# A change to a kernel

A Trainium2 kernel in Tile. Each change is traced through the code before it is run; then its result is given, and at the end why.

## The inputs

From the reference program:

~~~python
kernel_name = 'mk_sandwich_d2_jaxref_r8_b8f403'
~~~

The reference program's inputs, by name, type and shape:

~~~text
L0_attn_x: float32 [4, 1024, 128]
L0_attn_W_in: float32 [512, 128]
L0_attn_conv_w: float32 [256, 1, 3]
L0_attn_conv_b: float32 [256]
L0_attn_W_xproj: float32 [40, 256]
L0_attn_W_dt: float32 [256, 8]
L0_attn_b_dt: float32 [256]
L0_attn_A_log: float32 [256, 16]
L0_attn_D: float32 [256]
L0_attn_W_out: float32 [128, 256]
L0_ffn_gate_w: float32 [8, 128]
L0_ffn_W1: float32 [8, 128, 512]
L0_ffn_b1: float32 [8, 512]
L0_ffn_W2: float32 [8, 512, 128]
L0_ffn_b2: float32 [8, 128]
L0_ffn_sW1: float32 [128, 512]
L0_ffn_sb1: float32 [512]
L0_ffn_sW2: float32 [512, 128]
L0_ffn_sb2: float32 [128]
L1_attn_Wq: float32 [128, 512]
L1_attn_Wkv: float32 [128, 1024]
L1_attn_Wout: float32 [512, 128]
L1_attn_lambda_q1: float32 [32]
L1_attn_lambda_k1: float32 [32]
L1_attn_lambda_q2: float32 [32]
L1_attn_lambda_k2: float32 [32]
L1_attn_gamma: float32 [64]
L1_ffn_ln1_w: float32 [128]
L1_ffn_ln1_b: float32 [128]
L1_ffn_ln2_w: float32 [128]
L1_ffn_ln2_b: float32 [128]
L1_ffn_smha_sim: float32 [128, 8]
L1_ffn_smha_gates: float32 [8]
L1_ffn_q_proj: float32 [8, 128, 128]
L1_ffn_k_proj: float32 [8, 128, 128]
L1_ffn_v_proj: float32 [8, 128, 128]
L1_ffn_o_proj: float32 [8, 128, 128]
L1_ffn_moe_sim: float32 [128, 8]
L1_ffn_moe_gates: float32 [8]
L1_ffn_w1: float32 [8, 128, 128]
L1_ffn_w2: float32 [8, 128, 128]
~~~

## The kernel

This version passes the check below. Parts that the changes do not touch are left out, as marked.

~~~python
import math
from contextlib import ExitStack
import concourse.bass as bass
import concourse.tile as tile
from concourse import mybir
from concourse._compat import with_exitstack
from concourse.masks import make_causal_mask, make_identity
F32 = mybir.dt.float32
AF = mybir.ActivationFunctionType
ALU = mybir.AluOpType
AX = mybir.AxisListType
PSUM = bass.MemoryType.PSUM
DRAM = bass.MemoryType.DRAM
P = 128
B, T, C = 4, 1024, 128
NB = T // P
HALF = 512
# ... lines 18 to 20 left out
E, FF = 8, 512
NK = FF // P
H, HD = 8, 32
LAMBDA_INIT = 0.8 - 0.6 * math.exp(-0.3 * 1)
RMS_EPS = 1e-8
LAG = 3
QG = 2
V_CW, V_CB, V_BDT, V_D, V_A = 0, 3, 4, 5, 6
NV = V_A + NS
def bc(ap, shape):
    return ap.unsqueeze(len(shape) - 1).to_broadcast(shape)
@with_exitstack
def model_kernel(ctx: ExitStack, tc: tile.TileContext, a: dict, out: bass.AP):
    nc = tc.nc
    const = ctx.enter_context(tc.tile_pool(name="const", bufs=1))
    small = ctx.enter_context(tc.tile_pool(name="small", bufs=3))
    x_d = a["x"].rearrange("b (n p) c -> b p n c", p=P)
    out_d = out.rearrange("b (n p) c -> b p n c", p=P)
    xs = [const.tile([P, NB, C], F32, name=f"x{b}") for b in range(B)]
# ... lines 40 to 61 left out
    ident = const.tile([P, P], F32, name="ident")
    make_identity(nc, ident)
    eps = const.tile([P, 1], F32, name="eps")
    nc.vector.memset(eps, LN_EPS)
    before = const.tile([P, E, E], F32, name="before")
# ... lines 67 to 69 left out
    def ln_stats(src, n):
        st = small.tile([P, NB, 6], F32, name="ln_st")
        mv = small.tile([P, NB, 2], F32, name="ln_mv")
# ... lines 73 to 77 left out
        rs = small.tile([P, NB], F32, name="ln_rs")
        nc.vector.reciprocal(rs[:, 0:n], sd[:, 0:n])
        return mv, rs
    def layernorm(dst, src, n):
        mv, rs = ln_stats(src, n)
        for i in range(n):
            nc.vector.tensor_scalar(
                dst[:, i, :], src[:, i, :], mv[:, i, 0:1], rs[:, i : i + 1], ALU.subtract, ALU.mult
            )
    def add_layernorm(dst, src, n, pool):
        y = pool.tile([P, n, C], F32, name="ln_y")
        layernorm(y, src, n)
        nc.vector.tensor_tensor(dst, dst, y, ALU.add)
    def transpose_blocks(dst, src, n, pool, tag):
        for g in range(0, n, 4):
            ps = pool.tile([P, HALF], F32, name="tr_ps", tag=tag)
            m = min(4, n - g)
            for i in range(m):
                nc.tensor.transpose(ps[:, i * P : (i + 1) * P], src[:, g + i, :], ident)
            nc.scalar.copy(dst[:, g * P : (g + m) * P], ps[:, 0 : m * P])
# ... lines 98 to 122 left out
    f1 = tc.alloc_tile_pool(name="f1", bufs=1, side="right")
    f2 = tc.alloc_tile_pool(name="f2", bufs=2, side="right")
    with ExitStack() as ph:
        ps = ph.enter_context(tc.tile_pool(name="l0_ps", bufs=2, space=PSUM))
        ps_y = ph.enter_context(tc.tile_pool(name="m_psy", bufs=1, space=PSUM))
        ps_h = ph.enter_context(tc.tile_pool(name="f_psh", bufs=2, space=PSUM))
        ps_e = ph.enter_context(tc.tile_pool(name="f_pse", bufs=1, space=PSUM))
        ps_s = ph.enter_context(tc.tile_pool(name="m_pss", bufs=1, space=PSUM))
# ... lines 131 to 136 left out
        def mamba(p1, p2, p3):
            xnTs = {}
            def front(b, h):
                if h == 0:
                    xn = p1.tile([P, NB, C], F32, name="m_xn")
# ... lines 142 to 145 left out
                    transpose_blocks(xnTs[b][:, 1 : T + 1], xn, NB, ps, "l0")
                xnT, t0 = xnTs[b], h * HALF
                uc = p2.tile([P, 2, HALF], F32, name="m_uc")
                zs = p2.tile([P, 2, HALF], F32, name="m_zs")
                for j in range(2):
                    pp = ps.tile([P, HALF], F32, name="m_pp", tag="l0")
                    for k in range(3):
                        nc.tensor.matmul(
                            pp, w_u[:, k, j * P : (j + 1) * P], xnT[:, t0 + k : t0 + k + HALF], start=k == 0, stop=k == 2
                        )
                    pin(nc.scalar.activation(uc[:, j, :], pp, AF.Silu, bias=vec[:, j, V_CB : V_CB + 1]))
                for j in range(2):
                    pp = ps.tile([P, HALF], F32, name="m_pp", tag="l0")
                    nc.tensor.matmul(
                        pp, w_in[:, DE + j * P : DE + (j + 1) * P], xnT[:, t0 + 1 : t0 + 1 + HALF], start=True, stop=True
                    )
                    pin(nc.scalar.activation(zs[:, j, :], pp, AF.Silu))
                proj = p2.tile([NPROJ, HALF], F32, name="m_proj")
                pp = ps.tile([P, HALF], F32, name="m_pp", tag="l0")
                for j in range(2):
                    nc.tensor.matmul(pp[0:NPROJ, :], w_x[:, j, :], uc[:, j, :], start=j == 0, stop=j == 1)
                nc.scalar.copy(proj, pp[0:NPROJ, :])
                bc_d = dr.tile([NPROJ, HALF], F32, name="m_bcd")
                nc.sync.dma_start(bc_d, proj)
                delta = p2.tile([P, 2, HALF], F32, name="m_delta")
                du = p2.tile([P, 2, HALF], F32, name="m_du")
# ... lines 172 to 174 left out
                for j in range(2):
                    bdt = vec[:, j, V_BDT : V_BDT + 1]
                    pp = ps.tile([P, HALF], F32, name="m_pp", tag="l0")
                    nc.tensor.matmul(pp, w_dt[:, j * P : (j + 1) * P], proj[0:DTR, :], start=True, stop=True)
                    nc.scalar.activation(ex[:, j, :], pp, AF.Abs, bias=bdt)
                    nc.vector.tensor_scalar(delta[:, j, :], pp, bdt, 0.0, ALU.add, ALU.max)
                pin(nc.scalar.activation(ex, ex, AF.Exp, scale=-1.0))
                pin(nc.scalar.activation(lg, ex, AF.Ln, bias=1.0))
                nc.gpsimd.tensor_scalar(ro, ex, 1.0, -1.0, ALU.add, ALU.add)
                nc.gpsimd.tensor_tensor(ex, ex, ro, ALU.subtract)
                nc.vector.tensor_tensor(delta, delta, lg, ALU.add)
                nc.vector.tensor_tensor(delta, delta, ex, ALU.add)
                nc.vector.tensor_tensor(du, delta, uc, ALU.mult)
                return uc, zs, bc_d, delta, du
            ready = front(0, 0)
            yield 30
            for g in range(2 * B):
                b, h = g // 2, g % 2
                uc, zs, bc_d, delta, du = ready
                if h == 0:
                    state = p2.tile([P, 2, NS], F32, name="m_state")
                y_ps = [ps_y.tile([P, HALF], F32, name=f"m_y{j}") for j in range(2)]
                for n in range(NS):
# ... lines 198 to 201 left out
                    for j in range(2):
                        da = p3.tile([P, HALF], F32, name="m_da", bufs=6)
                        pin(nc.scalar.activation(da, delta[:, j, :], AF.Exp, scale=neg_a[:, j, n : n + 1]))
                        hb = p3.tile([P, HALF], F32, name="m_hb", bufs=6)
                        nc.gpsimd.tensor_tensor(hb, du[:, j, :], bt, ALU.mult)
                        hh = ps_s.tile([P, HALF], F32, name="m_hh")
                        nc.vector.tensor_tensor_scan(
                            hh, da, hb, 0.0 if h == 0 else state[:, j, n : n + 1], ALU.mult, ALU.add
                        )
                        if h == 0:
                            nc.vector.tensor_copy(state[:, j, n : n + 1], hh[:, HALF - 1 : HALF])
                        nc.vector.tensor_tensor(hb, hh, ct, ALU.mult)
                        nc.tensor.matmul(y_ps[j], ident, hb, start=n == 0, stop=n == NS - 1)
                    yield 5.2
                    if n == NS - 7 and g + 1 < 2 * B:
                        ready = front((g + 1) // 2, (g + 1) % 2)
                        yield 8
                y = uc
                for j in range(2):
                    nc.vector.scalar_tensor_tensor(
                        y[:, j, :], uc[:, j, :], vec[:, j, V_D : V_D + 1], y_ps[j], ALU.mult, ALU.add
                    )
                nc.vector.tensor_tensor(y, y, zs, ALU.mult)
                po = ps.tile([P, 4, C], F32, name="m_po", tag="l0")
# ... lines 226 to 232 stand in the diff
            xn = f2.tile([P, 4, C], F32, name="f_xn")
            layernorm(xn, xh, 4)
            xnT = f2.tile([P, HALF], F32, name="f_xnT")
            transpose_blocks(xnT, xn, 4, ps, "l0")
            lg = ps.tile([P, 4, E], F32, name="f_lg", tag="l0")
            for i in range(4):
                nc.tensor.matmul(lg[:, i, :], xnT[:, i * P : (i + 1) * P], gate_w, start=True, stop=True)
            mx = f1.tile([P, 4], F32, name="f_mx")
            nc.vector.tensor_reduce(mx, lg, AX.X, ALU.max)
            pr = f1.tile([P, 4, E], F32, name="f_pr")
            nc.vector.tensor_tensor(pr, lg, bc(mx, [P, 4, E]), ALU.subtract)
            pin(nc.scalar.activation(pr, pr, AF.Exp))
            s2 = f1.tile([P, 4, E], F32, name="f_s2")
            top2(s2, pr, 4, f1)
            nc.vector.tensor_tensor(pr, pr, s2, ALU.mult)
            comb = f1.tile([P, 4, E + 1], F32, name="f_comb")
            nc.vector.memset(comb[:, :, E : E + 1], 1.0)
            normalized(comb[:, :, 0:E], pr, 4, f1)
            combT = f2.tile([E + 1, HALF], F32, name="f_combT")
            tp = ps.tile([P, HALF], F32, name="f_ct", tag="l0")
            for i in range(4):
                nc.tensor.transpose(tp[0 : E + 1, i * P : (i + 1) * P], comb[:, i, :], ident)
            nc.scalar.copy(combT, tp[0 : E + 1, :])
            cb_d = dr.tile([E, HALF], F32, name="f_cbd")
            nc.sync.dma_start(cb_d, combT[0:E, :])
            yield 10
            def up(e):
                ht = f2.tile([P, NK, HALF], F32, name="f_ht")
                for k in range(NK):
                    hp = ps_h.tile([P, HALF], F32, name="f_hp")
                    nc.tensor.matmul(hp, w1[:, e, k * P : (k + 1) * P], xnT, start=True, stop=True)
                    i = e * NK + k
                    pin(nc.scalar.activation(ht[:, k, :], hp, AF.Gelu, bias=b1[:, i : i + 1]))
# ... lines 266 to 268 left out
            ht = up(E)
            for i, e in enumerate(order):
                nxt = up(order[i + 1]) if e < E - 1 or e == E else None
                yp = ps_e.tile([P, HALF], F32, name="f_yp")
                if e == E:
                    nc.tensor.matmul(yp, b2, combT, start=True, stop=False)
                for k in range(NK):
                    nc.tensor.matmul(yp, w2[:, e, k, :], ht[:, k, :], start=k == 0 and e < E, stop=k == NK - 1)
                if e == E:
                    nc.scalar.copy(acc, yp)
                else:
                    cb = f2.tile([P, HALF], F32, name="f_cb")
                    nc.sync.dma_start(cb, cb_d[e, :].partition_broadcast(P))
                    nc.vector.tensor_tensor(cb, yp, cb, ALU.mult)
                    nc.gpsimd.tensor_tensor(acc, acc, cb, ALU.add)
                ht = nxt
                yield 10
# ... lines 286 to 292 stand in the diff
                if running is None and ready:
                    running = experts(*ready.pop(0))
                    at_f = max(at_f, at_m)
                if running is not None and at_f <= at_m:
                    took = next(running, None)
                    if took is None:
                        running = None
                    else:
                        at_f += took
                    continue
                took = next(m, "end")
                if took == "end":
                    break
                if took is None:
                    ready.append(halves.pop(0))
                else:
                    at_m += took
            return running, ready
        halves = [(b, h) for b in range(B) for h in range(2)]
# ... lines 312 to 316 left out
        wb = ctx.enter_context(tc.tile_pool(name="wb", bufs=1, reuse_waits="tile"))
        w_q = load(wb, "w_q", [P, 2 * H * HD], a["w_q"], nc.sync)
        w_kv = load(wb, "w_kv", [P, 4 * H * HD], a["w_kv"], nc.sync)
        w_out = load(wb, "w_out", [P, 4, C], a["w_out"].rearrange("(k p) c -> p k c", p=P), nc.sync)
        lams = load(wb, "lams", [P, 4, HD], a["lams"].partition_broadcast(P).rearrange("p (k d) -> p k d", k=4), nc.sync)
        gam = load(wb, "gam", [P, 1], a["gam"].unsqueeze(1), nc.sync)
        lnw = load(wb, "lnw", [P, 4, C], a["lnw"].partition_broadcast(P).rearrange("p (k d) -> p k d", k=4), nc.sync)
        sims = load(wb, "sims", [P, 2 * E], a["sims"], nc.sync)
        gates = load(wb, "gates", [P, 2 * E], a["gates"].partition_broadcast(P), nc.sync)
        ew = {}
        for nm in ("q_proj", "k_proj", "v_proj", "o_proj", "e_w1", "e_w2"):
            ew[nm] = load(wb, nm, [P, E, P], a[nm].rearrange("e c h -> c e h"), nc.sync)
        for _ in running or ():
            pass
        for bh in ready:
            for _ in experts(*bh):
                pass
    f2.release()
    f1.release()
    wa.release()
    with ExitStack() as ph:
        p1 = ph.enter_context(tc.tile_pool(name="d1", bufs=1))
        p2 = ph.enter_context(tc.tile_pool(name="d2", bufs=2))
# ... lines 340 to 345 stand in the diff
        nc.vector.tensor_reduce(le, lm, AX.X, ALU.add)
        nc.scalar.activation(le, le, AF.Exp)
        nlam = p1.tile([P, 1], F32, name="d_nlam")
        nc.vector.tensor_tensor(nlam, le[:, 1:2], le[:, 0:1], ALU.subtract)
# ... lines 350 to 386 stand in the diff
                                g = slice((2 * s + c) * HD, (2 * s + c + 1) * HD)
                                if nm == "q":
# ... lines 389 to 517 stand in the diff
        ps = ph.enter_context(tc.tile_pool(name="r_ps", bufs=3, space=PSUM))
        ps_y = ph.enter_context(tc.tile_pool(name="r_psy", bufs=1, space=PSUM))
        ps_2 = ph.enter_context(tc.tile_pool(name="r_ps2", bufs=2, space=PSUM))
        causal = p1.tile([P, P], F32, name="causal")
        make_causal_mask(nc, causal, mask_val=-3.0e38)
        ones = p1.tile([P, P], F32, name="ones")
        nc.vector.memset(ones, 1.0)
        sq = p1.tile([P, 2 * E], F32, name="r_sq")
        nc.vector.tensor_tensor(sq, sims, sims, ALU.mult)
        cs = ps.tile([P, 2 * E], F32, name="r_cs", tag="rps")
        nc.tensor.matmul(cs, ones, sq, start=True, stop=True)
        nc.scalar.activation(sq, cs, AF.Sqrt)
        nc.vector.tensor_scalar_max(sq, sq, 1e-12)
        rq = p1.tile([P, 2 * E], F32, name="r_rq")
        nc.vector.reciprocal(rq, sq)
        simn = p1.tile([P, 2 * E], F32, name="r_simn")
        nc.vector.tensor_tensor(simn, sims, rq, ALU.mult)
        nc.scalar.activation(gates, gates, AF.Sigmoid)
        sel4 = p1.tile([P, E, P], F32, name="sel4")
        for g in range(4):
            rows = slice(g * 32, (g + 1) * 32)
            nc.vector.tensor_copy(sel4[rows, :, :], bc(ident[rows, g * 32 : g * 32 + E], [32, E, P]))
        def spread_rows(w, nm, bufs):
            wT = p1.tile([P, T], F32, name=nm, bufs=bufs)
            for g in range(2):
                tp = ps.tile([P, HALF], F32, name="r_tw", tag="rps")
                for i in range(4):
                    nc.tensor.transpose(tp[:, i * P : (i + 1) * P], w[:, g * 4 + i, :, :].rearrange("p a c -> p (a c)"), ident)
                nc.scalar.copy(wT[:, g * HALF : (g + 1) * HALF], tp)
            return wT
        def spread(wT, e, h):
            out = ps_2.tile([P, 2, HALF], F32, name="r_bp", tag="rps2")
            for j in range(2):
                g = (e % 4 + j) * 32
                nc.tensor.matmul(
                    out[:, j, :],
                    sel4[g : g + 32, e + j, :],
                    wT[g : g + 32, h * HALF : (h + 1) * HALF],
                    start=True,
                    stop=True,
                )
            return out
        def weighted(src, wT, h, nm):
            ts = [p1.tile([P, 4, HALF], F32, name=nm, bufs=2) for _ in range(2)]
            for e in range(0, E, 2):
                bp = spread(wT, e, h)
                nc.vector.tensor_tensor(
                    ts[e // 4][:, e % 4 : e % 4 + 2, :], bp, src.unsqueeze(1).to_broadcast([P, 2, HALF]), ALU.mult
                )
            return ts
        def affine(t, k):
            for o, op in ((0, ALU.mult), (1, ALU.add)):
                w = lnw[:, k + o, :].unsqueeze(1).to_broadcast([P, NB, C])
                nc.vector.tensor_tensor(t, t, w, op)
        def gating(rw, nT, n, k):
            sq = p2.tile([P, NB, C], F32, name="g_sq", tag="r_pt")
            nc.scalar.activation(sq, n, AF.Square)
            nn = p1.tile([P, NB], F32, name="g_nn")
            nc.vector.tensor_reduce(nn, sq, AX.X, ALU.add)
            nc.scalar.activation(nn, nn, AF.Sqrt)
            nc.vector.tensor_scalar_max(nn, nn, 1e-12)
            rn = p1.tile([P, NB], F32, name="g_rn")
            nc.vector.reciprocal(rn, nn)
            lp = ps.tile([P, NB, E], F32, name="g_lp", tag="rps")
# ... lines 582 to 584 left out
            nc.vector.tensor_tensor(l, lp, bc(rn, [P, NB, E]), ALU.mult)
            nc.vector.tensor_tensor(l, l, gates[:, k * E : (k + 1) * E].unsqueeze(1).to_broadcast([P, NB, E]), ALU.subtract)
# ... lines 587 to 589 left out
            nc.vector.tensor_reduce(no, on, AX.X, ALU.max)
# ... lines 591 to 593 left out
            nc.vector.tensor_tensor(t2, t2, bc(no, [P, NB, E]), ALU.mult)
            nc.vector.tensor_tensor(on, on, t2, ALU.max)
            nc.vector.tensor_scalar_max(l, l, 0.0)
            nc.scalar.activation(l, l, AF.Exp)
# ... lines 598 to 604 left out
        def batch(b):
# ... lines 606 to 617 left out
            wT = spread_rows(rw, "r_wT", 2)
            yield 11
            qkv = {nm: p1.tile([P, T], F32, name=f"r_{nm}", bufs=1 if nm == "v_proj" else 2) for nm in ("q_proj", "k_proj", "v_proj")}
            for h in range(2):
                cols = slice(h * HALF, (h + 1) * HALF)
                ns = weighted(nT[:, cols], wT, h, "r_ns")
                yield 3
                for nm in ("q_proj", "k_proj", "v_proj"):
                    pp = ps.tile([P, HALF], F32, name="r_pp", tag="rps")
                    for e in range(E):
                        nc.tensor.matmul(pp, ew[nm][:, e, :], ns[e // 4][:, e % 4, :], start=e == 0, stop=e == E - 1)
                    nc.scalar.copy(qkv[nm][:, cols], pp)
                    yield 7
            q, k = qkv["q_proj"], qkv["k_proj"]
            v = p1.tile([P, NB * P], F32, name="r_v", bufs=2)
            transpose_blocks(v, qkv["v_proj"].rearrange("p (n c) -> p n c", c=P), NB, ps, "rps")
            yield 2
            hs = xin
            se = p1.tile([P, NB], F32, name="r_se")
            ri = p1.tile([P, NB], F32, name="r_ri")
            for h in range(2):
                pT = p1.tile([P, NB, 4, P], F32, name="r_pT")
                for qb in range(h * 4, h * 4 + 4):
                    nk = (qb + 1) * P
                    sp = ps_2.tile([P, T], F32, name="r_sp", tag="rps2")
                    for c in range(0, nk, HALF):
                        cols = slice(c, min(c + HALF, nk))
                        nc.tensor.matmul(sp[:, cols], q[:, qb * P : nk], k[:, cols], start=True, stop=True)
                    nc.vector.tensor_tensor(sp[:, qb * P : nk], sp[:, qb * P : nk], causal, ALU.add)
                    m = small.tile([P, 1], F32, name="r_m")
                    nc.vector.tensor_reduce(m, sp[:, 0:nk], AX.X, ALU.max)
                    nc.vector.tensor_scalar_mul(m, m, -SC)
                    pt = p2.tile([P, T], F32, name="r_pt")
                    nc.scalar.activation(pt[:, 0:nk], sp[:, 0:nk], AF.Exp, bias=m, scale=SC, accum_out=se[:, qb : qb + 1])
                    tp = ps_2.tile([P, NB, P], F32, name="r_tp", tag="rps2")
                    for kb in range(qb + 1):
                        nc.tensor.transpose(tp[:, kb, :], pt[:, kb * P : (kb + 1) * P], ident)
                    nc.scalar.copy(pT[:, 0 : qb + 1, qb - h * 4, :], tp[:, 0 : qb + 1, :])
                    yield 3 + qb * 0.5
                op = ps.tile([P, 4, P], F32, name="r_op", tag="rps")
                for kb in range(h * 4 + 4):
                    lo = max(0, kb - h * 4)
                    nc.tensor.matmul(
                        op[:, lo:, :], v[:, kb * P : (kb + 1) * P], pT[:, kb, lo:, :], start=kb == 0, stop=kb == h * 4 + 3
                    )
                oT = p1.tile([P, HALF], F32, name="r_oT", tag="r_half")
                nc.scalar.copy(oT, op.rearrange("p a c -> p (a c)"))
                nc.vector.reciprocal(ri[:, h * 4 : h * 4 + 4], se[:, h * 4 : h * 4 + 4])
                yield 5
                as_ = weighted(oT, wT, h, "r_as")
                yield 3
                for i in range(4):
                    po = ps.tile([P, C], F32, name="r_po", tag="rps")
                    for e in range(E):
                        nc.tensor.matmul(po, as_[e // 4][:, e % 4, i * P : (i + 1) * P], ew["o_proj"][:, e, :], start=e == 0, stop=e == E - 1)
                    n = h * 4 + i
                    nc.vector.scalar_tensor_tensor(hs[:, n, :], po, ri[:, n : n + 1], xin[:, n, :], ALU.mult, ALU.add)
                    yield 2.5
            n2 = p1.tile([P, NB, C], F32, name="r_n", bufs=2)
            layernorm(n2, hs, NB)
            affine(n2, 2)
            yield 6
            nT = p1.tile([P, T], F32, name="r_nT", bufs=2)
            transpose_blocks(nT, n2, NB, ps, "rps")
            yield 3
            gating(rw, nT, n2, 1)
            wT = spread_rows(rw, "r_wT2", 1)
            yield 11
            for h in range(2):
                cols = slice(h * HALF, (h + 1) * HALF)
                yp = ps_y.tile([P, HALF], F32, name="r_yp")
                def up(e):
                    it = p2.tile([P, 2, HALF], F32, name="r_it")
                    for j in range(2):
                        ip = ps.tile([P, HALF], F32, name="r_ip", tag="rps")
                        nc.tensor.matmul(ip, ew["e_w1"][:, e + j, :], nT[:, cols], start=True, stop=True)
                        nc.scalar.activation(it[:, j, :], ip, AF.Gelu)
                    nc.vector.tensor_tensor(it, it, spread(wT, e, h), ALU.mult)
                    return it
                it = up(0)
                for e in range(0, E, 2):
                    nxt = up(e + 2) if e < E - 2 else None
                    for j in range(2):
                        nc.tensor.matmul(yp, ew["e_w2"][:, e + j, :], it[:, j, :], start=e + j == 0, stop=e + j == E - 1)
                    it = nxt
                    yield 4
                yT = p1.tile([P, 4, P], F32, name="r_yT", tag="r_half")
                nc.vector.tensor_copy(yT.rearrange("p a c -> p (a c)"), yp)
                tp = ps.tile([P, 4, C], F32, name="r_tp2", tag="rps")
                for i in range(4):
# ... lines 708 to 714 stand in the diff
        waiting = list(range(B))
        streams = [[0.0, batch(waiting.pop(0))], [float(LEAD), batch(waiting.pop(0))]]
        while streams:
            st = min(streams, key=lambda x: x[0])
            took = next(st[1], None)
            if took is not None:
                st[0] += took
            elif waiting:
                st[1] = batch(waiting.pop(0))
            else:
                streams.remove(st)
def kernel(**inputs):
    import numpy as np
    import concourse.bacc as bacc
    from concourse.bass_utils import run_bass_kernel_spmd as run
    def L0(n):
# ... lines 731 to 735 left out
    arrays = {
        "x": L0("attn_x"),
        "w_in": L0("attn_W_in").T,
# ... lines 739 to 748 left out
        "conv": L0("attn_conv_w")[:, 0, :].T.reshape(-1),
        "w_x": np.concatenate([w_x[nb:], w_x[:nb]], axis=0).T,
        "w_dt": L0("attn_W_dt").T,
        "w_o": L0("attn_W_out").T,
        "gate_w": L0("ffn_gate_w").T,
        "w1": L0("ffn_W1"),
        "sw1": L0("ffn_sW1"),
        "b1": np.concatenate([L0("ffn_b1"), L0("ffn_sb1")[None]], axis=0).reshape(-1, P).T,
# ... lines 757 to 760 left out
        "w_kv": L1("attn_Wkv"),
        "w_out": L1("attn_Wout"),
# ... lines 763 to 780 left out
    res = nc.dram_tensor("out_dram", (B, T, C), F32, kind="ExternalOutput").ap()
# ... lines 782 to 785 left out
~~~

## The check

Each version is built for the chip and then run in the instruction-level simulator with its race detector on. The run must end, and the outputs must be finite and agree with the reference within bounds. A version can fail by a data race, a semaphore race, a deadlock, NaN or inf, wrong values, a read of memory that it has not written, or a refusal by the build. The simulator fills memory that was never written with NaN and refuses most reads of bytes that still belong to an earlier tile. Tile gives a tile its slot at its first write; tiles of one tag take their slots in the order in which the code first writes them, while other ready work may be reordered; a deadlock over slots is found when the kernel is built.

## Change 1, to the kernel above

~~~diff
--- before.py
+++ after.py
@@ -226,7 +226,7 @@
                 for i in range(4):
                     for j in range(2):
                         nc.tensor.matmul(po[:, i, :], y[:, j, i * P : (i + 1) * P], w_o[:, j, :], start=j == 0, stop=j == 1)
-                add_layernorm(xs[b][:, h * 4 : h * 4 + 4, :], po, 4, small)
+                add_layernorm(xs[b][:, h * 4 : h * 4 + 4, :], po, 4, p1)
                 yield None
         def experts(b, h):
             xh = xs[b][:, h * 4 : h * 4 + 4, :]
@@ -286,7 +286,7 @@
             tp = ps.tile([P, 4, C], F32, name="f_tp", tag="l0")
             for i in range(4):
                 nc.tensor.transpose(tp[:, i, :], acc[:, i * P : (i + 1) * P], ident)
-            add_layernorm(xh, tp, 4, small)
+            add_layernorm(xh, tp, 4, f1)
         def side_by_side(m):
             ready, running, at_m, at_f = [], None, 0.0, 0.0
             while True:
@@ -340,6 +340,16 @@
         dr = ph.enter_context(tc.tile_pool(name="d_dram", bufs=2, space=DRAM))
         ps_s = ph.enter_context(tc.tile_pool(name="d_pss", bufs=3, space=PSUM))
         ps_v = ph.enter_context(tc.tile_pool(name="d_psv", bufs=2, space=PSUM))
+        mvs = p1.tile([P, B * NB, 2], F32, name="d_mvs")
+        for b in range(B):
+            st = p2.tile([P, NB, 6], F32, name="d_st")
+            for i in range(NB):
+                nc.vector.bn_stats(st[:, i, :], xs[b][:, i, :])
+                nc.vector.bn_aggr(mvs[:, b * NB + i, :], st[:, i, :])
+        rss = p1.tile([P, B * NB], F32, name="d_rss")
+        for part in (slice(0, (B - 1) * NB), slice((B - 1) * NB, B * NB)):
+            nc.scalar.activation(rss[:, part], mvs[:, part, 1], AF.Sqrt, bias=eps)
+            nc.vector.reciprocal(rss[:, part], rss[:, part])
         lm = p1.tile([P, 2, HD], F32, name="d_lm")
         nc.vector.tensor_tensor(lm, lams[:, 0:4:2, :], lams[:, 1:4:2, :], ALU.mult)
         le = p1.tile([P, 2], F32, name="d_le")
@@ -350,37 +360,47 @@
         nc.vector.tensor_scalar_add(nlam, nlam, -LAMBDA_INIT)
         for k in range(4):
             nc.vector.tensor_scalar(w_out[:, k, :], w_out[:, k, :], gam, 1.0 - LAMBDA_INIT, ALU.mult, ALU.mult)
-        for b in range(B):
-            xn = p1.tile([P, NB, C], F32, name="d_xn")
-            layernorm(xn, xs[b], NB)
-            xnT = p1.tile([P, T], F32, name="d_xnT")
-            transpose_blocks(xnT, xn, NB, ps_v, "dpv")
-            v = p1.tile([P, NB, 2 * H * HD], F32, name="d_v")
-            for i in range(NB):
-                pp = ps_v.tile([P, HALF], F32, name="d_pp", tag="dpv")
-                nc.tensor.matmul(pp, xnT[:, i * P : (i + 1) * P], w_kv[:, 2 * H * HD :], start=True, stop=True)
-                nc.scalar.copy(v[:, i, :], pp)
-            oT = p1.tile([P, 4, T], F32, name="d_oT")
-            ses = p1.tile([P, NB, H, 2], F32, name="d_ses", bufs=2)
-            qk = {}
-            def queries_keys(hp):
+        sum2 = p1.tile([P, 16, 2], F32, name="d_sum2")
+        nc.vector.memset(sum2, 0.0)
+        for a in range(2):
+            nc.vector.memset(sum2[a * 64 : (a + 1) * 64, :, a : a + 1], 1.0)
+        sel2 = p1.tile([P, 2, 64], F32, name="d_sel2")
+        for g in range(4):
+            rows = slice(g * 32, (g + 1) * 32)
+            nc.vector.tensor_copy(sel2[rows, :, :], bc(ident[rows, g * 32 : g * 32 + 2], [32, 2, 64]))
+        class Batch:
+            def __init__(self, b):
+                self.b, self.qk, self.v, self.oT = b, {}, {}, {}
+                self.ses = p2.tile([P, NB, H, 2], F32, name="d_ses")
+            def front(self):
+                xn = p1.tile([P, NB, C], F32, name="d_w")
+                for i in range(NB):
+                    n = self.b * NB + i
+                    nc.vector.tensor_scalar(
+                        xn[:, i, :], xs[self.b][:, i, :], mvs[:, n, 0:1], rss[:, n : n + 1], ALU.subtract, ALU.mult
+                    )
+                self.xnT = p1.tile([P, T], F32, name="d_xnT")
+                for g in range(2):
+                    def turn(ps, g=g):
+                        for i in range(4):
+                            nc.tensor.transpose(ps[:, i * P : (i + 1) * P], xn[:, g * 4 + i, :], ident)
+                    yield turn, lambda ps, g=g: nc.scalar.copy(self.xnT[:, g * HALF : (g + 1) * HALF], ps)
+            def heads(self, hp):
                 for a in range(2):
                     q = p2.tile([P, T], F32, name="d_q", bufs=4)
                     k = p2.tile([P, HALF], F32, name="d_k", bufs=4)
-                    qk[2 * hp + a] = q, k
+                    self.qk[2 * hp + a] = q, k
                 for w, sc, nm in ((w_q, HD**-0.5, "q"), (w_kv, 1.0, "k")):
-                    st = p2.tile([P, T], F32, name=f"d_{nm}s", bufs=1)
+                    st = p1.tile([P, T], F32, name="d_qks")
                     for c in range(2):
                         cols = slice(c * HALF, (c + 1) * HALF)
-                        pp = ps_v.tile([P, HALF], F32, name="d_pp", tag="dpv")
-                        nc.tensor.matmul(pp, w[:, hp * P : (hp + 1) * P], xnT[:, cols], start=True, stop=True)
-                        nc.vector.tensor_scalar_mul(st[:, cols], pp, sc)
-                        if c == 0:
-                            yield
+                        def project(ps):
+                            nc.tensor.matmul(ps, w[:, hp * P : (hp + 1) * P], self.xnT[:, cols], start=True, stop=True)
+                        yield project, lambda ps: nc.scalar.activation(st[:, cols], ps, AF.Copy, scale=sc)
                     fl = dr.tile([P, T], F32, name=f"d_{nm}f")
                     nc.sync.dma_start(fl, st)
                     for a in range(2):
-                        q, k = qk[2 * hp + a]
+                        q, k = self.qk[2 * hp + a]
                         for s in range(2):
                             src = slice((2 * a + s) * HD, (2 * a + s + 1) * HD)
                             for c in range(2):
@@ -389,129 +409,241 @@
                                     nc.sync.dma_start(q[g, :], fl[src, :])
                                 else:
                                     nc.sync.dma_start(k[g, :], fl[src, c * HALF : (c + 1) * HALF])
-                    yield
-            class Unit:
-                def __init__(self, h, qb, wT):
-                    self.h, self.qb, self.wT = h, qb, wT
-                    self.sp, self.pe = [], []
-                    self.se = ses[:, qb, h, :]
-                def products(self):
-                    q, k = qk[self.h]
-                    for s in range(2):
-                        sp = ps_s.tile([P, T], F32, name="d_sp")
-                        for c in range(2):
-                            g = slice((2 * s + c) * HD, (2 * s + c + 1) * HD)
+                v = self.v[hp] = p2.tile([P, NB, P], F32, name="d_v")
+                for g in range(2):
+                    def project(ps):
+                        for i in range(4):
+                            t0 = (g * 4 + i) * P
                             nc.tensor.matmul(
-                                sp[:, c * HALF : (c + 1) * HALF],
-                                q[g, self.qb * P : (self.qb + 1) * P],
-                                k[g, :],
+                                ps[:, i * P : (i + 1) * P],
+                                self.xnT[:, t0 : t0 + P],
+                                w_kv[:, 2 * H * HD + hp * P : 2 * H * HD + (hp + 1) * P],
                                 start=True,
                                 stop=True,
                             )
-                        self.sp.append(sp)
-                def exponents(self, s):
-                    m = small.tile([P, 1], F32, name="d_m", bufs=6)
-                    nc.vector.tensor_reduce(m, self.sp[s], AX.X, ALU.max, negate=True)
-                    pt = p2.tile([P, T], F32, name=f"d_pt{s}", tag=f"d_pt{s}", bufs=LAG + 2 - s)
-                    nc.scalar.activation(pt, self.sp[s], AF.Exp, bias=m, accum_out=self.se[:, s : s + 1])
-                    self.pe.append(pt)
-                def factor(self):
-                    self.cf = small.tile([P, 1], F32, name="d_cf", bufs=6)
-                    nc.vector.reciprocal(self.cf, self.se[:, 1:2])
-                    nc.vector.tensor_scalar(self.cf, self.cf, self.se[:, 0:1], nlam, ALU.mult, ALU.mult)
-                def combined(self):
-                    p, p_2 = self.pe
-                    if self.h % 2 == 0:
-                        nc.gpsimd.tensor_scalar_mul(p_2, p_2, self.cf)
-                        nc.gpsimd.tensor_tensor(p, p, p_2, ALU.add)
-                    else:
-                        nc.vector.scalar_tensor_tensor(p, p_2, self.cf, p, ALU.mult, ALU.add)
-                def turned(self, c):
-                    a, qi = self.h % 2, self.qb % QG
-                    tp = ps_v.tile([P, 4, P], F32, name="d_tp", tag="dpv")
-                    for i in range(4):
-                        kb = c * 4 + i
-                        nc.tensor.transpose(tp[:, i, :], self.pe[0][:, kb * P : (kb + 1) * P], ident)
-                    nc.scalar.copy(self.wT[c][:, :, a, qi * P : (qi + 1) * P], tp)
-                def values(self, c):
-                    hp, g = self.h // 2, self.qb // QG
-                    op = ps_v.tile([P, QG * P], F32, name="d_op", tag="dpv")
-                    for i in range(4):
-                        for a in range(2):
-                            h = 2 * hp + a
+                    yield project, lambda ps: nc.scalar.copy(v[:, g * 4 : g * 4 + 4, :].rearrange("p n c -> p (n c)"), ps)
+            def tail(self):
+                sp = p1.tile([P, NB * 4, 16, 2], F32, name="d_sp1")
+                s1 = self.ses[:, :, :, 0].rearrange("p n (j a) -> p (n j) a", a=2)
+                nc.vector.tensor_copy(sp, s1.unsqueeze(2).to_broadcast([P, NB * 4, 16, 2]))
+                sT = p1.tile([P, T], F32, name="d_sT")
+                rn = p1.tile([P, T], F32, name="d_rn")
+                def squares(sq, h, js):
+                    for j in js:
+                        nc.scalar.activation(sq[:, j, :], self.oT[j][:, h * HALF : (h + 1) * HALF], AF.Square)
+                sq = p1.tile([P, 4, HALF], F32, name="d_w")
+                for h in range(2):
+                    cols = slice(h * HALF, (h + 1) * HALF)
+                    def turn(ps):
+                        for i in range(4):
+                            blk = sp[:, (h * 4 + i) * 4 : (h * 4 + i + 1) * 4, :, :]
+                            nc.tensor.transpose(ps[:, i * P : (i + 1) * P], blk.rearrange("p j r a -> p (j r a)"), ident)
+                    yield turn, lambda ps: nc.scalar.activation(sT[:, cols], ps, AF.Copy, scale=RMS_EPS)
+                    squares(sq, 0, (2 * h, 2 * h + 1))
+                for h in range(2):
+                    cols = slice(h * HALF, (h + 1) * HALF)
+                    def sums(ps):
+                        for j in range(4):
                             nc.tensor.matmul(
-                                op[a * 64 : (a + 1) * 64, :],
-                                v[:, c * 4 + i, h * 64 : (h + 1) * 64],
-                                self.wT[c][:, i, a, :],
-                                start=i == 0,
-                                stop=i == 3,
+                                ps[j * 32 : (j + 1) * 32, :],
+                                sum2.rearrange("p r a -> p (r a)"),
+                                sq[:, j, :],
+                                start=True,
+                                stop=True,
                             )
-                    dst = oT[:, hp, g * QG * P : (g + 1) * QG * P]
-                    if c == 0:
-                        nc.vector.tensor_copy(dst, op)
-                    else:
-                        nc.vector.tensor_tensor(dst, dst, op, ALU.add)
-            for _ in queries_keys(0):
-                pass
-            with tc.manual_schedule():
-                units, last = [], H * NB - 1
-                prep = iter(())
-                for n in range(H * NB + LAG + QG + 1):
-                    if n <= last:
-                        hp, g, qi, a = n // (2 * NB), n // (2 * QG), n // 2 % QG, n % 2
-                        if n % (2 * NB) == 0 and hp < H // 2 - 1:
-                            prep = queries_keys(hp + 1)
-                        if n % (2 * QG) == 0:
-                            wT = [p2.tile([P, 4, 2, QG * P], F32, name=f"d_wT{c}") for c in range(2)]
-                        u = Unit(2 * hp + a, g * QG % NB + qi, wT)
-                        units.append(u)
+                    yield sums, lambda ps: nc.scalar.copy(rn[:, cols], ps)
+                    if h == 0:
+                        sq = p1.tile([P, 4, HALF], F32, name="d_w")
+                        squares(sq, 1, (0, 1))
+                        yield None
+                        squares(sq, 1, (2, 3))
+                nc.scalar.activation(rn, rn, AF.Sqrt, scale=1.0 / (2 * HD))
+                nc.gpsimd.tensor_tensor(rn, rn, sT, ALU.add)
+                yield None
+                nc.vector.reciprocal(rn, rn)
+                for h in range(2):
+                    cols = slice(h * HALF, (h + 1) * HALF)
+                    for j in range(4):
+                        rows = slice(j * 32, (j + 1) * 32)
+                        def spread(ps):
+                            nc.tensor.matmul(
+                                ps, sel2[rows, :, :].rearrange("k a c -> k (a c)"), rn[rows, cols], start=True, stop=True
+                            )
+                        yield spread, lambda ps: nc.vector.tensor_tensor(
+                            self.oT[j][:, cols], self.oT[j][:, cols], ps, ALU.mult
+                        )
+                pr = p1.tile([P, NB, C], F32, name="d_w")
+                mv = p1.tile([P, NB, 2], F32, name="d_mv")
+                st = p2.tile([P, NB, 6], F32, name="d_st")
+                for i in range(NB):
+                    def project(ps):
+                        for j in range(4):
+                            nc.tensor.matmul(
+                                ps[:, 0:C], self.oT[j][:, i * P : (i + 1) * P], w_out[:, j, :], start=j == 0, stop=j == 3
+                            )
+                    yield project, lambda ps: nc.scalar.copy(pr[:, i, :], ps[:, 0:C])
+                    nc.vector.bn_stats(st[:, i, :], pr[:, i, :])
+                    nc.vector.bn_aggr(mv[:, i, :], st[:, i, :])
+                rs = p1.tile([P, NB], F32, name="d_rs")
+                nc.scalar.activation(rs, mv[:, :, 1], AF.Sqrt, bias=eps)
+                yield None
+                nc.vector.reciprocal(rs, rs)
+                for g in range(2):
+                    for i in range(g * 4, g * 4 + 4):
+                        nc.vector.tensor_scalar(
+                            pr[:, i, :], pr[:, i, :], mv[:, i, 0:1], rs[:, i : i + 1], ALU.subtract, ALU.mult
+                        )
+                    yield None
+                nc.vector.tensor_tensor(xs[self.b], xs[self.b], pr, ALU.add)
+        class Unit:
+            def __init__(self, batch, h, qb, wT):
+                self.batch, self.h, self.qb, self.wT = batch, h, qb, wT
+                self.pe = [None, None]
+                self.se = batch.ses[:, qb, h, :]
+            def products(self):
+                q, k = self.batch.qk[self.h]
+                self.sp = [ps_s.tile([P, T], F32, name="d_sp") for _ in range(2)]
+                for s in (1, 0):
+                    for c in range(2):
+                        g = slice((2 * s + c) * HD, (2 * s + c + 1) * HD)
+                        nc.tensor.matmul(
+                            self.sp[s][:, c * HALF : (c + 1) * HALF],
+                            q[g, self.qb * P : (self.qb + 1) * P],
+                            k[g, :],
+                            start=True,
+                            stop=True,
+                        )
+            def maximum(self, s):
+                self.m = small.tile([P, 1], F32, name="d_m", bufs=6)
+                nc.vector.tensor_reduce(self.m, self.sp[s], AX.X, ALU.max, negate=True)
+            def exponents(self, s):
+                pt = self.pe[s] = p2.tile([P, T], F32, name=f"d_pt{s}", tag=f"d_pt{s}", bufs=LAG + 2 - 2 * s)
+                nc.scalar.activation(pt, self.sp[s], AF.Exp, bias=self.m, accum_out=self.se[:, s : s + 1])
+            def factor(self):
+                self.cf = small.tile([P, 1], F32, name="d_cf", bufs=6)
+                nc.vector.reciprocal(self.cf, self.se[:, 1:2])
+                nc.vector.tensor_scalar(self.cf, self.cf, self.se[:, 0:1], nlam, ALU.mult, ALU.mult)
+            def combined(self):
+                p, p_2 = self.pe
+                if self.h % 2 == 0:
+                    nc.gpsimd.tensor_tensor(p_2, p_2, self.cf.to_broadcast([P, T]), ALU.mult)
+                    nc.gpsimd.tensor_tensor(p, p, p_2, ALU.add)
+                else:
+                    nc.vector.scalar_tensor_tensor(p, p_2, self.cf, p, ALU.mult, ALU.add)
+            def turned(self, c):
+                a, qi = self.h % 2, self.qb % QG
+                tp = ps_v.tile([P, 4, P], F32, name="d_tp", tag="dpv")
+                for i in range(4):
+                    kb = c * 4 + i
+                    nc.tensor.transpose(tp[:, i, :], self.pe[0][:, kb * P : (kb + 1) * P], ident)
+                nc.scalar.copy(self.wT[c][:, :, a, qi * P : (qi + 1) * P], tp)
+            def values(self, c):
+                hp, g = self.h // 2, self.qb // QG
+                op = ps_v.tile([P, QG * P], F32, name="d_op", tag="dpv")
+                for i in range(4):
+                    for a in range(2):
+                        nc.tensor.matmul(
+                            op[a * 64 : (a + 1) * 64, :],
+                            self.batch.v[hp][:, c * 4 + i, a * 64 : (a + 1) * 64],
+                            self.wT[c][:, i, a, :],
+                            start=i == 0,
+                            stop=i == 3,
+                        )
+                if hp not in self.batch.oT:
+                    self.batch.oT[hp] = p2.tile([P, T], F32, name="d_oT", bufs=6)
+                dst = self.batch.oT[hp][:, g * QG * P : (g + 1) * QG * P]
+                if c == 0:
+                    nc.vector.tensor_copy(dst, op)
+                else:
+                    nc.vector.tensor_tensor(dst, dst, op, ALU.add)
+        def begin(*steps):
+            for st in steps:
+                both = next(st, "end")
+                if both != "end":
+                    break
+            if both in (None, "end"):
+                return lambda: None
+            ps = ps_v.tile([P, HALF], F32, name="d_x", tag="dpv")
+            both[0](ps)
+            return lambda: both[1](ps)
+        def chain(*gens):
+            for g in gens:
+                yield from g
+        BU = H * NB
+        PU = 2 * NB
+        batches = [Batch(0)]
+        for both in chain(batches[0].front(), batches[0].heads(0)):
+            ps = ps_v.tile([P, HALF], F32, name="d_x", tag="dpv")
+            both[0](ps)
+            both[1](ps)
+        with tc.manual_schedule():
+            units, last = [], B * BU - 1
+            prep = tail = iter(())
+            for n in range(last + LAG + QG + 2):
+                bi, r = n // BU, n % BU
+                u, old = None, units[n - 1] if 0 <= n - 1 <= last else None
+                if n <= last:
+                    hp, g, qi, a = r // PU, r // (2 * QG), r // 2 % QG, r % 2
+                    batch = batches[bi]
+                    if r % PU == 0:
+                        if hp < H // 2 - 1:
+                            prep = batch.heads(hp + 1)
+                        elif bi < B - 1:
+                            batches.append(Batch(bi + 1))
+                            prep = chain(batches[-1].front(), batches[-1].heads(0))
+                    if n % (2 * QG) == 0:
+                        wT = [p2.tile([P, 4, 2, QG * P], F32, name=f"d_wT{c}") for c in range(2)]
+                    u = Unit(batch, 2 * hp + a, g * QG % NB + qi, wT)
+                    units.append(u)
+                if bi > 0 and r == LAG + QG + 3:
+                    tail = batches[bi - 1].tail()
+                took = lambda: None
+                if n % 2 == 0:
+                    if u:
                         u.products()
+                        took = begin(prep, tail)
+                    took()
+                    if u:
+                        u.maximum(0)
+                    if old:
+                        old.factor()
+                    if 0 <= n - LAG <= last:
+                        units[n - LAG].turned(0)
+                    if u:
                         u.exponents(0)
-                    if 0 <= n - 1 <= last:
-                        units[n - 1].factor()
-                    if n <= last:
-                        next(prep, None)
+                        u.maximum(1)
+                    if 0 <= n - LAG <= last:
+                        units[n - LAG].turned(1)
+                    if u:
+                        u.exponents(1)
+                    if old:
+                        old.combined()
+                else:
+                    took = begin(tail, prep)
+                    if u:
+                        u.products()
+                    took()
+                    if u:
+                        u.maximum(0)
+                        u.exponents(0)
+                    if old:
+                        old.factor()
+                        old.combined()
                     for c in range(2):
                         m = n - LAG - 1 - c * QG
                         if 0 <= m <= last and m % (2 * QG) == 2 * QG - 1:
                             units[m].values(c)
                     if 0 <= n - LAG <= last:
+                        units[n - LAG].turned(1)
                         units[n - LAG].turned(0)
-                        units[n - LAG].turned(1)
-                    if 0 <= n - 1 <= last:
-                        units[n - 1].combined()
-                    if n <= last:
+                    if u:
+                        u.maximum(1)
                         u.exponents(1)
-            r1 = p1.tile([P, NB, H], F32, name="d_r1")
-            nc.vector.reciprocal(r1, ses[:, :, :, 0])
-            at = v.rearrange("p n (h d) -> p n h d", h=H)
-            ss = p1.tile([P, NB, H], F32, name="d_ss")
-            for i in range(NB):
-                tp = ps_v.tile([P, H, 2 * HD], F32, name="d_tp2", tag="dpv")
-                for j in range(4):
-                    nc.tensor.transpose(tp[:, 2 * j : 2 * j + 2, :].rearrange("p a c -> p (a c)"), oT[:, j, i * P : (i + 1) * P], ident)
-                nc.vector.tensor_tensor(at[:, i, :, :], tp, bc(r1[:, i, :], [P, H, 2 * HD]), ALU.mult)
-                sq = p2.tile([P, H, 2 * HD], F32, name="d_sq", tag="d_pt1", bufs=LAG + 1)
-                nc.scalar.activation(sq, at[:, i, :, :], AF.Square)
-                nc.vector.tensor_reduce(ss[:, i, :], sq, AX.X, ALU.add)
-            nc.scalar.activation(ss, ss, AF.Sqrt, scale=1.0 / (2 * HD))
-            nc.vector.tensor_scalar_add(ss, ss, RMS_EPS)
-            rn = p1.tile([P, NB, H], F32, name="d_rn")
-            nc.vector.reciprocal(rn, ss)
-            aT = oT
-            for i in range(NB):
-                nc.vector.tensor_tensor(at[:, i, :, :], at[:, i, :, :], bc(rn[:, i, :], [P, H, 2 * HD]), ALU.mult)
-                tp = ps_v.tile([P, 4, P], F32, name="d_tp3", tag="dpv")
-                for j in range(4):
-                    nc.tensor.transpose(tp[:, j, :], at[:, i, 2 * j : 2 * j + 2, :].rearrange("p a c -> p (a c)"), ident)
-                nc.scalar.copy(aT[:, :, i * P : (i + 1) * P], tp)
-            for g in range(2):
-                po = ps_v.tile([P, 4, C], F32, name="d_po", tag="dpv")
-                for i in range(4):
-                    t0 = (g * 4 + i) * P
-                    for j in range(4):
-                        nc.tensor.matmul(po[:, i, :], aT[:, j, t0 : t0 + P], w_out[:, j, :], start=j == 0, stop=j == 3)
-                add_layernorm(xs[b][:, g * 4 : g * 4 + 4, :], po, 4, small)
+        for both in batches[-1].tail():
+            if both:
+                ps = ps_v.tile([P, HALF], F32, name="d_x", tag="dpv")
+                both[0](ps)
+                both[1](ps)
     with ExitStack() as ph:
         p1 = ph.enter_context(tc.tile_pool(name="r1", bufs=1))
         p2 = ph.enter_context(tc.tile_pool(name="r2", bufs=2))
@@ -708,7 +840,7 @@
                     nc.tensor.transpose(tp[:, i, :], yT[:, i, :], ident)
                 blk = slice(h * 4, h * 4 + 4)
                 nc.vector.tensor_tensor(hs[:, blk, :], hs[:, blk, :], tp, ALU.add)
-                add_layernorm(xs[b][:, blk, :], hs[:, blk, :], 4, small)
+                add_layernorm(xs[b][:, blk, :], hs[:, blk, :], 4, p1)
                 nc.sync.dma_start(out_d[b, :, blk, :], xs[b][:, blk, :])
                 yield 4
         LEAD = 60
~~~

### Trace

1. Hunks in order.
   - `add_layernorm` in mamba, experts and the last phase takes `ln_y` from `p1`, `f1`, `p1` instead of `small`.
   - New `mvs`, `rss` hold layernorm statistics for all of `xs`.
   - New `sum2`, `sel2` are selector matrices.
   - `Batch` has `front`, `heads` and `tail` generators. Its tags include `d_w`, `d_xnT`, `d_qks`, `d_q`, `d_k`, `d_v`, `d_sp1`, `d_sT`, `d_rn`, `d_oT`, `d_ses`.
   - `Unit` allocates both `d_sp` tiles together. `d_pt1` gets 3 slots.
   - `begin` takes `d_x` from tag `dpv`. One loop now runs over 256 units, and a last `tail` follows.

2. `ln_y` move. `y` is written whole by `layernorm` for n = 4 before the add reads it, in every pool. One slot only serialises successive calls. Closed.

3. Selector arithmetic. `sum2` is flattened to 32 columns r·2+a, with ones on partitions of half a. The four matmuls of `sums` write rows j·32..j·32+31 of one bank, one quadrant each. The Trainium skill's PSUM page puts zero regions at bank × quadrant, so one `start=True` does not clear another's bits. `sel2` picks row j·32+a of `rn` and spreads it to rows a·64... Leaving out the softmax division is made up for by `RMS_EPS` times the sum: o/(rms(o)+eps·s). The values agree.

4. Late binding. `project` and the evacuation lambdas read `cols`, `st`, `g`, `i` from the generator frame. `begin` calls `both[0](ps)` at once, and `took()` runs before the next `begin`, so the frame has not moved on. Closed by the order `took = begin(...)`, then `took()`.

5. SBUF total in bytes, printed tiles of the middle phase.
   - p1: 1292 + 8192 (`d_w`) + 5·4096 + 96 = 30060.
   - p2: 1408 + 16384 + 8192 + 8192 + 32768 + 24576 + 20480 + 12288 = 124288.
   - `wb` 35460, const at least 17156, small about 1100.
   - Sum about 208064 against about 212,800. Left-out const lines and padding could use the margin, so no finding rests here.
   - PSUM: 3·2 + 2 = 8 banks, which fits.

6. Do `d_sp`'s three slots suffice for two tiles per unit? Unit n's two tiles are both read by `exponents(0)` and `exponents(1)` inside iteration n, before `products` of n+1. `d_pt1`: at most units n−1 and n are live, with 3 slots. `d_pt0`: n..n+3 are live, with 5 slots. `d_wT` group G is last read at n = 4G+9, and group G+2 is first written at 4G+11. All close.

7. `d_oT`, 6 slots, 4 per batch. In batch b+1 the pairs 0 and 1 take slots at r = 7 and 23; pair 2 at r = 39 needs one of batch b's. Tail trips from r = 8: eight by r = 15, ten in r = 16..31 (odd slots plus 28 and 30), then 33, 35, 37, 39, which makes 22. First 22 yields of `tail`: 2 turns, sums, None, sums, None, 8 spreads, 8 projects; the 22nd is project i = 7, the last read of `oT`. At r = 39 `begin(tail, prep)` precedes `values`, so the slots are free in code order. Tight, but closed.

8. `d_w`, one slot: `pr` of the tail ends at r = 45, and the next `front` writes at r = 48. Closed.

9. `d_v`: `p2.tile([P, NB, P], F32, name="d_v")` with pool `bufs=2`. Do three pairs' values ever overlap? `v[0]` is written in the prologue. `heads(1)` starts at n = 0. While `bi` is 0, `tail` is `iter(())`, so every n, even or odd, advances `prep`. Six yields: q at 0, 1; k at 2, 3; v at 4, 5. Thus `v[1]` is first written at n = 4, and both slots are in use.
   `heads(2)` starts at n = 16: q at 16, 17, k at 18, 19, v at 20, 21. `v[2]` is first written by the `nc.scalar.copy` that `took()` issues at n = 20.

10. When is `v[0]` read last? `m = n - LAG - 1 - c * QG`, with LAG 3 and QG 2. Pair 0 is units 0..15, and m = 15 satisfies m % 4 == 3. For c = 0 that is n = 19; for c = 1 it is n = 21. `values(1)` at n = 21 reads `self.batch.v[hp][:, c * 4 + i, ...]` with hp = 0, blocks 4..7. So the write of `v[2]` at n = 20 needs the slot of `v[0]`, whose last reader is issued at n = 21.

11. Does another order let that reader go first?
    - In code order, the copy at n = 20 precedes `exponents(0)` and `exponents(1)` of unit 20 on ScalarE, whose queue the Trainium skill (PSUM page) calls strict FIFO. The `products` of unit 21 need `d_sp` slots that those exponents free, and on PE they come before `values(1)`. That is a cycle.
    - With reordering, `d_x` of n = 20 holds one of the two `dpv` slots until its copy runs. `d_x` of n = 21 is first written ahead of `op` in the same tag, and its copy also goes to `v[2]`, so it holds the other slot. `op` of `values(1)` then has no bank, while both copies wait on the read by `values(1)`. The cycle stands again.

12. Is the count of six right? In `heads`, two values of `c` for each of q and k, and two values of `g` for v, with no bare yield. The next pairs differ only in detail: at bi ≥ 1, `heads(1)` writes v at r = 4, while the previous batch's pair 3 is read until r = 5. The same clash returns there.

13. Weighing. Arithmetic, banks, selectors and the other tags close; the SBUF sum is near its limit without a shown overflow. The third `d_v` tile wants a slot one iteration before its holder's last reader, and both the engine order and the `dpv` slots close the cycle. The forecast is a slot deadlock found while building.

Verdict before the run: it deadlocks (chance of passing: 4 in 100).

### Result

The version deadlocked.

~~~text
DeadlockException: Deadlock detected!
Tile d_v_6912 (needed by I-6918, InstTensorCopy from kernel.py::424) is waiting for a slot of tag 'd_v' (without tag= or offset=, a tile's tag is its name) of pool 'd2' (bufs=2); all of that tag's slots are held by d_v_6149, d_v_6294.
Tile d_tp_6934 (needed by I-6935, InstMatmult from kernel.py::538) is waiting for a slot of tag 'dpv' of pool 'd_psv' (bufs=2); all of that tag's slots are held by d_tp_6924, d_x_6913.
If the tiles on a line above must be live at the same time, raise bufs= for their tag or give some of them another tag.
  line 914, in kernel: with tile.TileContext(nc) as tc:
~~~

## Trying a fix

Steps 9 and 10 found this: d_v_6912 is v[2], and d_v_6149 and d_v_6294 are v[0] and v[1]. Step 12's clash is the same. In the message, however, dpv is held by d_tp_6924 and d_x_6913. Later preparation frees the slot without more SBUF.

~~~diff
--- before.py
+++ after.py
@@ -586,5 +586,5 @@
                     hp, g, qi, a = r // PU, r // (2 * QG), r // 2 % QG, r % 2
                     batch = batches[bi]
-                    if r % PU == 0:
+                    if r % PU == 2:
                         if hp < H // 2 - 1:
                             prep = batch.heads(hp + 1)
~~~

The third v is now written at n = 22, after values(1) at n = 21; later batches write v[1] at r = 6, after r = 5. For d_oT, tail reaches its 22nd step at r = 37, before r = 39. Each heads ends before its pair starts, and the next front at r = 50 follows the end of pr. No space is added. A fault hidden by the deadlock, or the near-full SBUF, remains the risk. Chance of passing: 88 in 100.

The patched version passed the check.

The run confirms that the later start clears the `d_v` deadlock, that the build finds room, and that the outputs agree; the patched version was not run on a chip. It cures the fault for the check with no extra order edge or slot. It gives up two iterations of lead: each pair's preparation now starts at `r % PU == 2`. The same line moves the next batch's `front`, so no other place needs mending.

## Why change 1 failed

The first write of a new tile waits for the displaced tile's last read. In a fixed order this deadlocks when that read needs work that stands behind the write on its engine. Here the copy into `v[2]` on ScalarE stands ahead of the exponents of unit 20, and the old pair's last `values(1)` follows products that need the `d_sp` slots those exponents free. Placing the new pair's first write of `v` after that `values(1)` removes the cycle; its q and k may still be prepared earlier, as the patch does. Before the change, `v` was one tile for the whole batch, filled before the manual schedule began; `queries_keys` prepared only q and k.

On a chip. The build stops while the instructions are being ordered, so no program exists and nothing reaches a chip.

The trace in hindsight. The forecast was right. Steps 9 and 10 decided it.

Step 11 errs in one link: "`d_x` of n = 21 is first written ahead of `op` in the same tag ... so it holds the other slot". Two `d_tp` tiles of n = 20 come first in that tag; the message shows one of them holding the slot and the other waiting. The ScalarE copy of the first is likely queued behind the blocked copy into `v[2]`.

Step 12's "The next pairs differ only in detail" is too wide. From the second batch on, the tail takes the odd trips, so pairs 2 and 3 write v at r = 24 and 40, after reads ending at r = 21 and 37.

Step 5 left the unprinted const lines and the padding open; the patched version, which changes no tile size or slot count, passed, so they fit.

To carry over. When a change runs a tile's producer ahead of its consumers in a fixed software schedule, count for each rotating tag the iteration of its first write against that of the displaced tile's last read, in the first batch too, where an empty generator lets another run at double rate.
